# A change to a kernel

A Trainium2 kernel in Tile. Each change is traced through the code before it is run; then its result is given, and at the end why.

## The inputs

From the reference program:

~~~python
kernel_name = 'mk_macaron_d2_jaxref_r8_f4e529'
~~~

The reference program's inputs, by name, type and shape:

~~~text
L0_attn_x: float32 [8, 256, 128]
L0_attn_W_dq: float32 [128, 32]
L0_attn_W_uq: float32 [32, 128]
L0_attn_W_dkv: float32 [128, 32]
L0_attn_W_uk: float32 [32, 128]
L0_attn_W_uv: float32 [32, 128]
L0_attn_W_o: float32 [128, 128]
L0_ffn_norm_weight: float32 [128]
L0_ffn_router_weight: float32 [8, 128]
L0_ffn_gate_up_weight: float32 [8, 704, 128]
L0_ffn_down_weight: float32 [8, 128, 352]
L0_ffn_residual_alpha: float32 []
L1_attn_gate_W: float32 [1152, 128]
L1_attn_value_W: float32 [128, 128]
L1_attn_gamma: float32 [128]
L1_attn_beta: float32 [128]
L1_ffn_W_r: float32 [128, 128]
L1_ffn_W_k: float32 [128, 128]
L1_ffn_W_v: float32 [128, 128]
L1_ffn_mu_r: float32 [128]
L1_ffn_mu_k: float32 [128]
~~~

## The kernel

This version passes the check below.

~~~python
from contextlib import ExitStack
import concourse.bass as bass
import concourse.tile as tile
from concourse import mybir
from concourse.masks import make_identity
from concourse._compat import with_exitstack
F32 = mybir.dt.float32
BF16 = mybir.dt.bfloat16
AF = mybir.ActivationFunctionType
ALU = mybir.AluOpType
AX = mybir.AxisListType
PSUM = bass.MemoryType.PSUM
P = 128
NG = 4
GT = 4
S = 256
E = 8
HID = 352
CH = ((0, 128), (128, 128), (256, 96))
NH = 16
DK = 8
DC = 32
SHIFTS = (0, -32, -16, -4, -1, 1, 4, 16, 32)
PAD = 32
NEG = -1e30
LN_EPS = 1e-5
RMS_EPS = 1e-6
@with_exitstack
def tile_macaron(ctx: ExitStack, tc: tile.TileContext, a: dict, out: bass.AP):
    nc = tc.nc
    const = ctx.enter_context(tc.tile_pool(name="const", bufs=1))
    wk = ctx.enter_context(tc.tile_pool(name="wk", bufs=2))
    ps_tp = ctx.enter_context(tc.tile_pool(name="ps_tp", bufs=2, space=PSUM))
    def ctile(name, shape, dtype=F32):
        return const.tile(shape, dtype, tag=name, name=name)
    x = [ctile(f"x{g}", [P, GT, P]) for g in range(NG)]
    xv = a["x"].rearrange("(g t p) d -> g p t d", p=P, t=GT)
    nc.sync.dma_start(out=x[0], in_=xv[0])
    norm_w = ctile("norm_w", [P, 1])
    nc.scalar.dma_start(out=norm_w, in_=a["norm_w"])
    router = ctile("router", [P, E])
    nc.scalar.dma_start(out=router, in_=a["routerT"])
    ha = ctile("ha", [P, 1])
    nc.scalar.dma_start(out=ha, in_=a["alpha"].partition_broadcast(P))
    gu = [ctile(f"gu{e}", [P, 2 * HID]) for e in range(E)]
    dw = [ctile(f"dw{e}", [P, len(CH), P]) for e in range(E)]
    for e in range(E):
        nc.sync.dma_start(out=gu[e], in_=a["guT"][e])
        nc.scalar.dma_start(
            out=dw[e][:, 0:2, :], in_=a["dwT"][e, 0:256, :].rearrange("(c p) d -> p c d", p=P)
        )
        nc.scalar.dma_start(out=dw[e][0:96, 2, :], in_=a["dwT"][e, 256:352, :])
        if e < NG - 1:
            nc.sync.dma_start(out=x[e + 1], in_=xv[e + 1])
    wd = ctile("wd", [P, 2 * DC])
    nc.sync.dma_start(out=wd[:, 0:DC], in_=a["W_dq"])
    nc.sync.dma_start(out=wd[:, DC : 2 * DC], in_=a["W_dkv"])
    wu = ctile("wu", [2 * DC, P])
    nc.sync.dma_start(out=wu[0:DC, :], in_=a["W_uq"])
    nc.sync.dma_start(out=wu[DC : 2 * DC, :], in_=a["W_uk"])
    wuv = ctile("wuv", [2 * DC, P])
    nc.sync.dma_start(out=wuv[DC : 2 * DC, :], in_=a["W_uv"])
    wo = ctile("wo", [P, P])
    nc.sync.dma_start(out=wo, in_=a["W_o"])
    wr = ctile("wr", [P, P])
    nc.sync.dma_start(out=wr, in_=a["WrT"])
    wkk = ctile("wkk", [P, P])
    nc.sync.dma_start(out=wkk, in_=a["WkT"])
    wv = ctile("wv", [P, P])
    nc.sync.dma_start(out=wv, in_=a["WvT"])
    mu_r = ctile("mu_r", [P, 1])
    nc.sync.dma_start(out=mu_r, in_=a["mu_r"])
    mu_k = ctile("mu_k", [P, 1])
    nc.sync.dma_start(out=mu_k, in_=a["mu_k"])
    vw = ctile("vw", [P, P])
    nc.sync.dma_start(out=vw, in_=a["valueT"])
    gw = ctile("gw", [P, len(SHIFTS) * P])
    nc.sync.dma_start(out=gw, in_=a["gateT"])
    gamma = ctile("gamma", [P, P])
    nc.sync.dma_start(out=gamma, in_=a["gamma"].partition_broadcast(P))
    beta = ctile("beta", [P, P])
    nc.sync.dma_start(out=beta, in_=a["beta"].partition_broadcast(P))
    ident = ctile("ident", [P, P])
    make_identity(nc, ident)
    ident_b = ctile("ident_b", [P, P], BF16)
    nc.vector.tensor_copy(ident_b, ident)
    lower = ctile("lower", [P, E, E])
    nc.gpsimd.memset(lower, 1.0)
    nc.gpsimd.affine_select(
        out=lower, in_=lower, compare_op=ALU.is_gt, fill=0.0, base=0,
        pattern=[[1, E], [-1, E]], channel_multiplier=0,
    )
    mask_q = ctile("mask_q", [P, 4, P], BF16)
    nc.gpsimd.memset(mask_q, 0.0)
    nc.gpsimd.affine_select(
        out=mask_q, in_=mask_q, compare_op=ALU.is_ge, fill=NEG, base=0,
        pattern=[[0, 4], [-1, P]], channel_multiplier=1,
    )
    mask_k = ctile("mask_k", [P, 4, P], BF16)
    nc.gpsimd.memset(mask_k, 0.0)
    nc.gpsimd.affine_select(
        out=mask_k, in_=mask_k, compare_op=ALU.is_ge, fill=NEG, base=0,
        pattern=[[0, 4], [1, P]], channel_multiplier=-1,
    )
    onerow = ctile("onerow", [P, 1])
    nc.vector.tensor_reduce(
        out=onerow, in_=ident.rearrange("p (j r) -> p j r", r=32)[:, :, DK], axis=AX.X, op=ALU.add
    )
    nc.vector.tensor_scalar(ha, ha, -0.5, 2.0, ALU.max, ALU.min)
    nc.vector.tensor_scalar(ha, ha, 0.5, None, ALU.mult)
    wup = ctile("wup", [2 * DC, NH, 32])
    nc.gpsimd.memset(wup, 0.0)
    nc.vector.tensor_copy(wup[:, :, 0:DK], wu.rearrange("p (h d) -> p h d", d=DK))
    mpad = [[ctile(f"mpad{b}{q}", [P, 4, 4, 32]) for q in range(2)] for b in range(2)]
    for row in mpad:
        for m in row:
            nc.gpsimd.memset(m, 0.0)
    def stats(src, moe=False):
        st = wk.tile([P, GT, 6], F32, tag="st", name="st", bufs=3)
        mv = wk.tile([P, GT, 2], F32, tag="mv", name="mv", bufs=3)
        for t in range(GT):
            nc.vector.bn_stats(st[:, t, :], src[:, t, :])
        for t in range(GT):
            nc.vector.bn_aggr(mv[:, t, :], st[:, t, :])
        n = 2 if moe else 1
        vv = wk.tile([P, n, GT], F32, tag=f"vv{n}", name="vv", bufs=3)
        nc.vector.tensor_scalar(vv[:, 0, :], mv[:, :, 1], LN_EPS, None, ALU.add)
        if moe:
            nc.vector.tensor_scalar(
                vv[:, 1, :], mv[:, :, 1], 1.0 + RMS_EPS, LN_EPS * RMS_EPS, ALU.mult, ALU.add
            )
        sd = wk.tile([P, n, GT], F32, tag=f"sd{n}", name="sd", bufs=3)
        nc.scalar.activation(sd, vv, AF.Sqrt)
        rs = wk.tile([P, n, GT], F32, tag=f"rs{n}", name="rs", bufs=3)
        nc.vector.reciprocal(rs, sd)
        return mv, rs
    def normalise(dst, src, mv, rs, k=0):
        for t in range(GT):
            nc.vector.tensor_scalar(
                dst[:, t, :], src[:, t, :], mv[:, t, 0:1], rs[:, k, t : t + 1],
                ALU.subtract, ALU.mult,
            )
    def transposed(src, n=GT):
        pt = ps_tp.tile([P, GT, P], F32, tag="tp", name="pt")
        for t in range(n):
            nc.tensor.transpose(pt[:, t, :], src[:, t, :], ident)
        return pt
    def layer_norm_T(g):
        mv, rs = stats(x[g])
        y = wk.tile([P, GT, P], F32, tag="y", name="y")
        normalise(y, x[g], mv, rs)
        return transposed(y)
    def moe_prep(g):
        mv, rs = stats(x[g], moe=True)
        n = wk.tile([P, GT, P], F32, tag="n", name="n")
        normalise(n, x[g], mv, rs, 1)
        pt = transposed(n)
        nT = wk.tile([P, GT * P], F32, tag="nT", name="nT")
        nc.scalar.activation(nT, pt.rearrange("p t d -> p (t d)"), AF.Copy, scale=norm_w)
        y = wk.tile([P, GT, P], F32, tag="y", name="y")
        normalise(y, x[g], mv, rs, 0)
        nc.vector.scalar_tensor_tensor(x[g], y, 0.5, x[g], ALU.mult, ALU.add)
        pl = ps_tp.tile([P, GT, E], F32, tag="tp", name="pl")
        for t in range(GT):
            nc.tensor.matmul(
                pl[:, t, :], lhsT=nT[:, bass.ts(t, P)], rhs=router, start=True, stop=True
            )
        mx = wk.tile([P, GT, 1], F32, tag="mx", name="mx")
        nc.vector.tensor_reduce(out=mx, in_=pl, axis=AX.X, op=ALU.max)
        lg = wk.tile([P, GT, E], F32, tag="lg", name="lg")
        nc.vector.tensor_tensor(lg, pl, mx.to_broadcast([P, GT, E]), ALU.subtract)
        ex = wk.tile([P, GT, E], F32, tag="ex", name="ex")
        nc.scalar.activation(ex, lg, AF.Exp)
        shape = [P, GT, E, E]
        other = ex.unsqueeze(2).to_broadcast(shape)
        own = ex.unsqueeze(3).to_broadcast(shape)
        gt = wk.tile(shape, F32, tag="gt", name="gt")
        nc.vector.tensor_tensor(gt, other, own, ALU.is_gt)
        eq = wk.tile(shape, F32, tag="eq", name="eq")
        nc.vector.tensor_tensor(eq, other, own, ALU.is_equal)
        nc.vector.tensor_tensor(eq, eq, lower.unsqueeze(1).to_broadcast(shape), ALU.mult)
        nc.vector.tensor_tensor(gt, gt, eq, ALU.add)
        rank = wk.tile([P, GT, E], F32, tag="rank", name="rank")
        nc.vector.tensor_reduce(out=rank, in_=gt, axis=AX.X, op=ALU.add)
        top = wk.tile([P, GT, E], F32, tag="top", name="top")
        nc.vector.scalar_tensor_tensor(top, rank, 2.0, ex, ALU.is_lt, ALU.mult)
        sm = wk.tile([P, GT, 1], F32, tag="sm", name="sm")
        nc.vector.tensor_reduce(out=sm, in_=top, axis=AX.X, op=ALU.add)
        ri = wk.tile([P, GT, 1], F32, tag="ri", name="ri")
        nc.vector.reciprocal(ri, sm)
        nc.vector.tensor_scalar(ri, ri, ha, None, ALU.mult)
        comb = wk.tile([P, GT, E], F32, tag="comb", name="comb")
        nc.vector.tensor_tensor(comb, top, ri.to_broadcast([P, GT, E]), ALU.mult)
        return nT, comb
    def moe_body(g, prepared, ps):
        nT, comb = prepared
        def down(e, h):
            po = ps.tile([P, GT, P], F32, tag="dn", name="po", bufs=2)
            for t in range(GT):
                for c, (_, k) in enumerate(CH):
                    nc.tensor.matmul(
                        po[:, t, :], lhsT=h[:k, c, bass.ts(t, P)], rhs=dw[e][:k, c, :],
                        start=(c == 0), stop=(c == len(CH) - 1),
                    )
            for t in range(GT):
                nc.vector.scalar_tensor_tensor(
                    x[g][:, t, :], po[:, t, :], comb[:, t, e : e + 1], x[g][:, t, :],
                    ALU.mult, ALU.add,
                )
        before = None
        for e in range(E):
            h = wk.tile([P, len(CH), GT * P], F32, tag="w8", name="h")
            for c, (c0, k) in enumerate(CH):
                pg = ps.tile([P, GT * P], F32, tag="mm", name="pg", bufs=4)
                nc.tensor.matmul(
                    pg[:k, :], lhsT=gu[e][:, c0 : c0 + k], rhs=nT, start=True, stop=True
                )
                pu = ps.tile([P, GT * P], F32, tag="mm", name="pu", bufs=4)
                nc.tensor.matmul(
                    pu[:k, :], lhsT=gu[e][:, HID + c0 : HID + c0 + k], rhs=nT,
                    start=True, stop=True,
                )
                sg = wk.tile([P, GT * P], F32, tag="w1", name="sg", bufs=3)
                nc.scalar.activation(sg[:k, :], pg[:k, :], AF.Silu)
                nc.vector.tensor_tensor(h[:k, c, :], sg[:k, :], pu[:k, :], ALU.mult)
            if before is not None:
                down(*before)
            before = (e, h)
        down(*before)
    def attn_prep(g):
        pt = layer_norm_T(g)
        yT = wk.tile([P, GT * P], F32, tag="nT", name="yT")
        nc.scalar.copy(yT, pt.rearrange("p t d -> p (t d)"))
        return yT
    def attn_body(g, yT, ps):
        def proj():
            return ps_tp.tile([P, GT * P], F32, tag="tp", name="pj")
        pc = proj()
        nc.tensor.matmul(pc[: 2 * DC, :], lhsT=wd, rhs=yT, start=True, stop=True)
        cT = wk.tile([2 * DC, GT * P], F32, tag="cT", name="cT")
        nc.scalar.copy(cT, pc[: 2 * DC, :])
        qT = wk.tile([P, 4, GT * P], F32, tag="qT", name="qT")
        kT = wk.tile([P, 4, GT * P], F32, tag="kT", name="kT")
        for hg in range(4):
            pq = proj()
            nc.tensor.matmul(
                pq, lhsT=wup[0:DC, 4 * hg : 4 * hg + 4, :].rearrange("p j r -> p (j r)"),
                rhs=cT[0:DC, :], start=True, stop=True,
            )
            nc.scalar.copy(qT[:, hg, :], pq)
            pk = proj()
            nc.tensor.matmul(
                pk, lhsT=wup[DC : 2 * DC, 4 * hg : 4 * hg + 4, :].rearrange("p j r -> p (j r)"),
                rhs=cT[DC : 2 * DC, :], start=True, stop=True,
            )
            nc.vector.tensor_scalar(kT[:, hg, :], pk, onerow, None, ALU.add)
        va = wk.tile([P, GT, NH, 32], F32, tag="va", name="va")
        nc.gpsimd.memset(va[:, :, :, DK:32], 1.0)
        pv = proj()
        for t in range(GT):
            nc.tensor.matmul(
                pv[:, bass.ts(t, P)], lhsT=cT[DC : 2 * DC, bass.ts(t, P)],
                rhs=wuv[DC : 2 * DC, :], start=True, stop=True,
            )
        nc.vector.tensor_copy(
            va[:, :, :, 0:DK], pv.rearrange("p (t h d) -> p t h d", h=NH, d=DK)
        )
        def scores(jp, rows, rt, cols, ct, mask):
            sc = ps.tile([P, 2, 4, P], F32, tag="sc", name="sc", bufs=2)
            if mask is not None:
                for jj in range(2):
                    nc.tensor.matmul(sc[:, jj], lhsT=ident_b, rhs=mask, start=True, stop=False)
            for hg in range(4):
                for jj in range(2):
                    r = slice(32 * (2 * jp + jj), 32 * (2 * jp + jj) + 32)
                    nc.tensor.matmul(
                        sc[:, jj, hg, :],
                        lhsT=rows[r, hg, bass.ts(rt, P)], rhs=cols[r, hg, bass.ts(ct, P)],
                        start=(mask is None), stop=(mask is None or hg == 3),
                    )
            return sc
        def greatest(b):
            t0, t1 = 2 * b, 2 * b + 1
            m0, m1 = mpad[b]
            tmp = wk.tile([P, 2, 4, 4], F32, tag="mtmp", name="mtmp")
            for jp in range(2):
                js = slice(2 * jp, 2 * jp + 2)
                def take(dst, sc):
                    nc.vector.tensor_reduce(out=dst, in_=sc, axis=AX.X, op=ALU.max, negate=True)
                take(m0[:, :, js, DK].rearrange("p h j -> p j h"), scores(jp, qT, t0, kT, t0, mask_q))
                take(tmp[:, 0, js, :], scores(jp, qT, t1, kT, t0, None))
                take(tmp[:, 1, js, :], scores(jp, qT, t1, kT, t1, mask_q))
            nc.vector.tensor_tensor(
                m1[:, :, :, DK].rearrange("p h j -> p j h"), tmp[:, 0], tmp[:, 1], ALU.min
            )
            for h2 in range(2):
                pm = ps_tp.tile([P, 2, 2, P], F32, tag="tp", name="pm")
                for i in range(2):
                    for q in range(2):
                        nc.tensor.transpose(
                            pm[:, i, q, :],
                            mpad[b][q][:, 2 * h2 + i].rearrange("p j r -> p (j r)"), ident,
                        )
                dst = qT[:, 2 * h2 : 2 * h2 + 2, b * S : (b + 1) * S]
                nc.vector.tensor_tensor(
                    dst, dst, pm.rearrange("p i q n -> p i (q n)"), ALU.add
                )
        def attend(b):
            t0, t1 = 2 * b, 2 * b + 1
            po = ps.tile([P, 4, S], F32, tag="po", name="po", bufs=1)
            def probs(dst, jp, kt, qt, mask):
                sc = scores(jp, kT, kt, qT, qt, mask)
                nc.scalar.activation(dst, sc, AF.Exp, scale=DK ** -0.5)
            def values(jp, ep0, ep1):
                for hg in range(4):
                    for t, ep, q in ((t0, ep0, slice(0, S)), (t1, ep1, slice(P, S))):
                        for jj in range(2):
                            j = 2 * jp + jj
                            nc.tensor.matmul(
                                po[32 * j : 32 * j + 32, hg, q],
                                lhsT=va[:, t, 4 * hg + j, :], rhs=ep[:, jj, hg, :],
                                start=(t == t0), stop=(t == t1),
                            )
            waiting = None
            for jp in range(2):
                ep0 = wk.tile([P, 2, 4, S], F32, tag="w8", name="ep0")
                ep1 = wk.tile([P, 2, 4, P], F32, tag="ep1", name="ep1")
                probs(ep0[:, :, :, 0:P], jp, t0, t0, mask_k)
                probs(ep0[:, :, :, P:S], jp, t0, t1, None)
                if waiting is not None:
                    values(*waiting)
                probs(ep1, jp, t1, t1, mask_k)
                waiting = (jp, ep0, ep1)
            values(*waiting)
            av = wk.tile([P, 4, S], F32, tag="av", name="av")
            nc.scalar.copy(av[:, 0:2, :], po[:, 0:2, :])
            nc.vector.tensor_copy(av[:, 2:4, :], po[:, 2:4, :])
            return av
        def project(b, av):
            o = wk.tile([P, 2, P], F32, tag="o", name="o")
            for q in range(2):
                pa = transposed(av[:, :, bass.ts(q, P)]).rearrange("p h (j r) -> p h j r", r=32)
                ri = wk.tile([P, 4, 4, 1], F32, tag="rden", name="rden")
                nc.vector.reciprocal(ri, pa[:, :, :, DK : DK + 1])
                nc.vector.tensor_tensor(
                    o[:, q, :].rearrange("p (h j d) -> p h j d", h=4, d=DK), pa[:, :, :, 0:DK],
                    ri.to_broadcast([P, 4, 4, DK]), ALU.mult,
                )
            pt = transposed(o, 2)
            oT = wk.tile([P, 2, P], F32, tag="oT", name="oT")
            nc.scalar.copy(oT, pt[:, 0:2, :])
            pr = ps_tp.tile([P, 2, P], F32, tag="tp", name="pr")
            for q in range(2):
                nc.tensor.matmul(pr[:, q, :], lhsT=oT[:, q, :], rhs=wo, start=True, stop=True)
            dst = x[g][:, 2 * b : 2 * b + 2, :]
            nc.vector.tensor_tensor(dst, dst, pr, ALU.add)
        greatest(0)
        greatest(1)
        av0 = attend(0)
        av1 = attend(1)
        project(0, av0)
        project(1, av1)
    def mix_prep(g):
        pt = layer_norm_T(g)
        yT = wk.tile([P, 2, S + 1], F32, tag="w6", name="yTs")
        nc.gpsimd.memset(yT[:, :, 0:1], 0.0)
        nc.scalar.copy(yT[:, :, 1 : S + 1], pt.rearrange("p (b t) d -> p b (t d)", b=2))
        now, prev = yT[:, :, 1 : S + 1], yT[:, :, 0:S]
        df = wk.tile([P, 2, S], F32, tag="w5", name="df")
        nc.gpsimd.tensor_tensor(df, now, prev, ALU.subtract)
        xk = wk.tile([P, 2, S], F32, tag="xk", name="xk")
        nc.vector.scalar_tensor_tensor(xk, df, mu_k, prev, ALU.mult, ALU.add)
        xr = wk.tile([P, 2, S], F32, tag="xr", name="xr")
        nc.vector.scalar_tensor_tensor(xr, df, mu_r, prev, ALU.mult, ALU.add)
        return xk, xr
    def mix_body(g, prepared, ps):
        xk, xr = (t.rearrange("p b s -> p (b s)") for t in prepared)
        pk = ps.tile([P, GT * P], F32, tag="mm", name="pk", bufs=4)
        nc.tensor.matmul(pk, lhsT=wkk, rhs=xk, start=True, stop=True)
        pr = ps.tile([P, GT, P], F32, tag="mm", name="pr", bufs=4)
        for t in range(GT):
            nc.tensor.matmul(pr[:, t, :], lhsT=xr[:, bass.ts(t, P)], rhs=wr, start=True, stop=True)
        rk = wk.tile([P, GT * P], F32, tag="w1", name="rk", bufs=3)
        nc.scalar.activation(rk, pk, AF.Relu)
        ka = wk.tile([P, GT * P], F32, tag="w2", name="ka")
        nc.gpsimd.tensor_tensor(ka, rk, rk, ALU.mult)
        r = wk.tile([P, GT, P], F32, tag="w4", name="r")
        nc.scalar.activation(r, pr, AF.Sigmoid)
        pv = ps.tile([P, GT, P], F32, tag="dn", name="pv", bufs=2)
        for t in range(GT):
            nc.tensor.matmul(pv[:, t, :], lhsT=ka[:, bass.ts(t, P)], rhs=wv, start=True, stop=True)
        rv = wk.tile([P, GT, P], F32, tag="w3", name="rv")
        nc.vector.scalar_tensor_tensor(rv, pv, 0.5, r, ALU.mult, ALU.mult)
        nc.gpsimd.tensor_tensor(x[g], x[g], rv, ALU.add)
    def mix_out(g, prepared, ps):
        mix_body(g, prepared, ps)
        nc.sync.dma_start(out=out.rearrange("(g t p) d -> g p t d", p=P, t=GT)[g], in_=x[g])
    def shift_prep(g):
        pt = layer_norm_T(g)
        yT = wk.tile([P, GT * P], F32, tag="nT", name="yT")
        nc.scalar.copy(yT, pt.rearrange("p t d -> p (t d)"))
        return yT
    def shift_body(g, yT, ps):
        pv = ps.tile([P, 2, S], F32, tag="mm", name="pv", bufs=4)
        nc.tensor.matmul(
            pv.rearrange("p b s -> p (b s)"), lhsT=vw, rhs=yT, start=True, stop=True
        )
        vT = wk.tile([P, 2, S + 2 * PAD], F32, tag="w6", name="vT")
        nc.scalar.copy(vT[:, :, PAD : PAD + S], pv)
        nc.scalar.copy(vT[:, :, 0:PAD], pv[:, :, S - PAD : S])
        nc.scalar.copy(vT[:, :, PAD + S : 2 * PAD + S], pv[:, :, 0:PAD])
        acc = {}
        for n, s in enumerate(SHIFTS):
            pg = ps.tile([P, 2, S], F32, tag="mm", name="pgt", bufs=4)
            nc.tensor.matmul(
                pg.rearrange("p b s -> p (b s)"), lhsT=gw[:, bass.ts(n, P)], rhs=yT,
                start=True, stop=True,
            )
            gs = wk.tile([P, 2, S], F32, tag="w1", name="gs", bufs=3)
            nc.scalar.activation(gs, pg, AF.Sigmoid)
            on = "gpsimd" if n % 3 == 1 else "vector"
            eng = getattr(nc, on)
            shifted = vT[:, :, PAD + s : PAD + s + S]
            if on not in acc:
                acc[on] = wk.tile([P, 2, S], F32, tag="w4" if on == "vector" else "w5", name=f"acc_{on}")
                eng.tensor_tensor(acc[on], gs, shifted, ALU.mult)
            else:
                pd = wk.tile([P, 2, S], F32, tag="w2" if on == "vector" else "w3", name=f"pd_{on}")
                eng.tensor_tensor(pd, gs, shifted, ALU.mult)
                eng.tensor_tensor(acc[on], acc[on], pd, ALU.add)
        nc.vector.tensor_tensor(acc["vector"], acc["vector"], acc["gpsimd"], ALU.add)
        po = ps.tile([P, GT, P], F32, tag="dn", name="po", bufs=2)
        flat = acc["vector"].rearrange("p b s -> p (b s)")
        for t in range(GT):
            nc.tensor.transpose(po[:, t, :], flat[:, bass.ts(t, P)], ident)
        mv, rs = stats(po)
        z = wk.tile([P, GT, P], F32, tag="y", name="z")
        normalise(z, po, mv, rs)
        shape = [P, GT, P]
        nc.gpsimd.tensor_tensor(x[g], x[g], beta.unsqueeze(1).to_broadcast(shape), ALU.add)
        nc.vector.tensor_tensor(z, z, gamma.unsqueeze(1).to_broadcast(shape), ALU.mult)
        nc.vector.tensor_tensor(x[g], x[g], z, ALU.add)
    stages = [
        (moe_prep, moe_body),
        (attn_prep, attn_body),
        (moe_prep, moe_body),
        (mix_prep, mix_body),
        (shift_prep, shift_body),
        (mix_prep, mix_out),
    ]
    todo = [(s, g) for s in range(len(stages)) for g in range(NG)]
    ready = stages[0][0](0)
    pool = None
    for i, (s, g) in enumerate(todo):
        now = ready
        if i + 1 < len(todo):
            s1, g1 = todo[i + 1]
            ready = stages[s1][0](g1)
        if g == 0 and s in (0, 1, 2):
            if pool is not None:
                pool.close()
            pool = ExitStack()
            ps = pool.enter_context(tc.tile_pool(name=f"ps{s}", bufs=2, space=PSUM))
        stages[s][1](g, now, ps)
    pool.close()
def kernel(**inputs):
    import numpy as np
    import concourse.bacc as bacc
    from concourse.bass_utils import run_bass_kernel_spmd
    def given(name):
        return np.asarray(inputs[name])
    host = {
        "x": given("L0_attn_x").reshape(-1, P),
        "W_dq": given("L0_attn_W_dq"),
        "W_dkv": given("L0_attn_W_dkv"),
        "W_uq": given("L0_attn_W_uq"),
        "W_uk": given("L0_attn_W_uk"),
        "W_uv": given("L0_attn_W_uv"),
        "W_o": given("L0_attn_W_o"),
        "norm_w": given("L0_ffn_norm_weight").reshape(P, 1),
        "routerT": given("L0_ffn_router_weight").T,
        "guT": given("L0_ffn_gate_up_weight").transpose(0, 2, 1),
        "dwT": given("L0_ffn_down_weight").transpose(0, 2, 1),
        "alpha": given("L0_ffn_residual_alpha").reshape(1),
        "gateT": given("L1_attn_gate_W").T,
        "valueT": given("L1_attn_value_W").T,
        "gamma": given("L1_attn_gamma"),
        "beta": given("L1_attn_beta"),
        "WrT": given("L1_ffn_W_r").T,
        "WkT": given("L1_ffn_W_k").T,
        "WvT": given("L1_ffn_W_v").T,
        "mu_r": given("L1_ffn_mu_r").reshape(P, 1),
        "mu_k": given("L1_ffn_mu_k").reshape(P, 1),
    }
    nc = bacc.Bacc("TRN2", target_bir_lowering=False, num_devices=1)
    arrays, args = {}, {}
    for name, v in host.items():
        v = np.ascontiguousarray(v)
        arrays[f"in_{name}"] = v
        args[name] = nc.dram_tensor(
            f"in_{name}", v.shape, mybir.dt.from_np(v.dtype), kind="ExternalInput"
        ).ap()
    out = nc.dram_tensor("out_0", (NG * GT * P, P), F32, kind="ExternalOutput").ap()
    with tile.TileContext(nc) as tc:
        tile_macaron(tc, args, out)
    r = run_bass_kernel_spmd(nc, [arrays], core_ids=[0])
    return r.results[0]["out_0"].reshape(8, S, P)
~~~

## The check

Each version is built for the chip and then run in the instruction-level simulator with its race detector on. The run must end, and the outputs must be finite and agree with the reference within bounds. A version can fail by a data race, a semaphore race, a deadlock, NaN or inf, wrong values, a read of memory that it has not written, or a refusal by the build. The simulator fills memory that was never written with NaN and refuses most reads of bytes that still belong to an earlier tile. Tile gives a tile its slot at its first write; tiles of one tag take their slots in the order in which the code first writes them, while other ready work may be reordered; a deadlock over slots is found when the kernel is built. The race detector takes semaphore waits and drains, with what follows from them, as order. Queue order serves between TensorE's matmuls and transposes, except in the row-tile case below; on another engine it does not order a compute instruction's write after an earlier compute instruction's read, whatever the distance. It also counts as data races, when nothing orders them, two engines on one PSUM bank and 32-partition quadrant, reads included; two matmuls from different row tiles of one tiling mode into one bank and quadrant; and two Pool instructions in which different Q7 cores both read or both write the same 16 partitions, the cores being counted from each operand's start partition. A wait on an engine's compute instruction covers its earlier compute instructions. Most reads of SBUF or PSUM bytes last written under another tensor's name are refused, padding included.

## Change 1, to the kernel above

~~~diff
--- before.py
+++ after.py
@@ -6,17 +6,25 @@
 from concourse._compat import with_exitstack
 F32 = mybir.dt.float32
 BF16 = mybir.dt.bfloat16
+F16 = mybir.dt.float16
+I32 = mybir.dt.int32
+U32 = mybir.dt.uint32
 AF = mybir.ActivationFunctionType
 ALU = mybir.AluOpType
 AX = mybir.AxisListType
 PSUM = bass.MemoryType.PSUM
+DRAM = bass.MemoryType.DRAM
 P = 128
 NG = 4
 GT = 4
 S = 256
 E = 8
 HID = 352
-CH = ((0, 128), (128, 128), (256, 96))
+NT = NG * GT
+NS = 39
+HC = (0, 128, 224)
+FAR = 8192.0
+ROUND = float(2**23)
 NH = 16
 DK = 8
 DC = 32
@@ -31,6 +39,7 @@
     const = ctx.enter_context(tc.tile_pool(name="const", bufs=1))
     wk = ctx.enter_context(tc.tile_pool(name="wk", bufs=2))
     ps_tp = ctx.enter_context(tc.tile_pool(name="ps_tp", bufs=2, space=PSUM))
+    dram = ctx.enter_context(tc.tile_pool(name="dram", bufs=1, space=DRAM))
     def ctile(name, shape, dtype=F32):
         return const.tile(shape, dtype, tag=name, name=name)
     x = [ctile(f"x{g}", [P, GT, P]) for g in range(NG)]
@@ -42,16 +51,17 @@
     nc.scalar.dma_start(out=router, in_=a["routerT"])
     ha = ctile("ha", [P, 1])
     nc.scalar.dma_start(out=ha, in_=a["alpha"].partition_broadcast(P))
-    gu = [ctile(f"gu{e}", [P, 2 * HID]) for e in range(E)]
-    dw = [ctile(f"dw{e}", [P, len(CH), P]) for e in range(E)]
+    gu = ctile("gu", [P, E, 2 * HID])
+    dw = ctile("dw", [P, E, len(HC), P])
+    nc.gpsimd.memset(dw[0:32, :, 2, :], 0.0)
+    for g in range(1, NG):
+        nc.sync.dma_start(out=x[g], in_=xv[g])
     for e in range(E):
-        nc.sync.dma_start(out=gu[e], in_=a["guT"][e])
+        nc.sync.dma_start(out=gu[:, e, :], in_=a["guT"][e])
         nc.scalar.dma_start(
-            out=dw[e][:, 0:2, :], in_=a["dwT"][e, 0:256, :].rearrange("(c p) d -> p c d", p=P)
-        )
-        nc.scalar.dma_start(out=dw[e][0:96, 2, :], in_=a["dwT"][e, 256:352, :])
-        if e < NG - 1:
-            nc.sync.dma_start(out=x[e + 1], in_=xv[e + 1])
+            out=dw[:, e, 0:2, :], in_=a["dwT"][e, 0:256, :].rearrange("(c p) d -> p c d", p=P)
+        )
+        nc.scalar.dma_start(out=dw[32:P, e, 2, :], in_=a["dwT"][e, 256:352, :])
     wd = ctile("wd", [P, 2 * DC])
     nc.sync.dma_start(out=wd[:, 0:DC], in_=a["W_dq"])
     nc.sync.dma_start(out=wd[:, DC : 2 * DC], in_=a["W_dkv"])
@@ -84,12 +94,43 @@
     make_identity(nc, ident)
     ident_b = ctile("ident_b", [P, P], BF16)
     nc.vector.tensor_copy(ident_b, ident)
-    lower = ctile("lower", [P, E, E])
-    nc.gpsimd.memset(lower, 1.0)
+    before = ctile("before", [P, P], BF16)
+    nc.gpsimd.memset(before, 1.0)
     nc.gpsimd.affine_select(
-        out=lower, in_=lower, compare_op=ALU.is_gt, fill=0.0, base=0,
-        pattern=[[1, E], [-1, E]], channel_multiplier=0,
-    )
+        out=before, in_=before, compare_op=ALU.is_gt, fill=0.0, base=0,
+        pattern=[[1, P]], channel_multiplier=-1,
+    )
+    ones_b = ctile("ones_b", [P, P], BF16)
+    nc.gpsimd.memset(ones_b, 1.0)
+    same_e = ctile("same_e", [P, E], BF16)
+    with nc.allow_low_precision("zeros and ones"):
+        nc.vector.tensor_reduce(
+            out=same_e, in_=ident.rearrange("p (t e) -> p e t", e=E), axis=AX.X, op=ALU.add
+        )
+    earlier = ctile("earlier", [P, NT, E], BF16)
+    nc.gpsimd.tensor_copy(earlier, same_e.unsqueeze(1).to_broadcast([P, NT, E]))
+    nc.gpsimd.affine_select(
+        out=earlier, in_=earlier, compare_op=ALU.is_gt, fill=0.0, base=0,
+        pattern=[[E, NT], [0, E]], channel_multiplier=-1,
+    )
+    iota_r = ctile("iota_r", [P, P], F16)
+    nc.gpsimd.iota(
+        iota_r, pattern=[[1, P]], base=0, channel_multiplier=0, allow_small_or_imprecise_dtypes=True
+    )
+    iota_t = ctile("iota_t", [P, NS])
+    nc.gpsimd.iota(
+        iota_t, pattern=[[1, NS]], base=0, channel_multiplier=0, allow_small_or_imprecise_dtypes=True
+    )
+    iota_e = ctile("iota_e", [P, E])
+    nc.gpsimd.iota(
+        iota_e, pattern=[[1, E]], base=0, channel_multiplier=0, allow_small_or_imprecise_dtypes=True
+    )
+    tok1 = ctile("tok1", [P, NT])
+    nc.gpsimd.iota(
+        tok1, pattern=[[P, NT]], base=1, channel_multiplier=1, allow_small_or_imprecise_dtypes=True
+    )
+    one8 = ctile("one8", [P, E])
+    nc.vector.memset(one8, 1.0)
     mask_q = ctile("mask_q", [P, 4, P], BF16)
     nc.gpsimd.memset(mask_q, 0.0)
     nc.gpsimd.affine_select(
@@ -150,10 +191,13 @@
         y = wk.tile([P, GT, P], F32, tag="y", name="y")
         normalise(y, x[g], mv, rs)
         return transposed(y)
-    def moe_prep(g):
+    def moe_route(g, r):
         mv, rs = stats(x[g], moe=True)
         n = wk.tile([P, GT, P], F32, tag="n", name="n")
         normalise(n, x[g], mv, rs, 1)
+        nc.sync.dma_start(
+            out=r["rows"].rearrange("(g t p) d -> g p t d", p=P, t=GT)[g], in_=n
+        )
         pt = transposed(n)
         nT = wk.tile([P, GT * P], F32, tag="nT", name="nT")
         nc.scalar.activation(nT, pt.rearrange("p t d -> p (t d)"), AF.Copy, scale=norm_w)
@@ -171,62 +215,187 @@
         nc.vector.tensor_tensor(lg, pl, mx.to_broadcast([P, GT, E]), ALU.subtract)
         ex = wk.tile([P, GT, E], F32, tag="ex", name="ex")
         nc.scalar.activation(ex, lg, AF.Exp)
-        shape = [P, GT, E, E]
-        other = ex.unsqueeze(2).to_broadcast(shape)
-        own = ex.unsqueeze(3).to_broadcast(shape)
-        gt = wk.tile(shape, F32, tag="gt", name="gt")
-        nc.vector.tensor_tensor(gt, other, own, ALU.is_gt)
-        eq = wk.tile(shape, F32, tag="eq", name="eq")
-        nc.vector.tensor_tensor(eq, other, own, ALU.is_equal)
-        nc.vector.tensor_tensor(eq, eq, lower.unsqueeze(1).to_broadcast(shape), ALU.mult)
-        nc.vector.tensor_tensor(gt, gt, eq, ALU.add)
-        rank = wk.tile([P, GT, E], F32, tag="rank", name="rank")
-        nc.vector.tensor_reduce(out=rank, in_=gt, axis=AX.X, op=ALU.add)
-        top = wk.tile([P, GT, E], F32, tag="top", name="top")
-        nc.vector.scalar_tensor_tensor(top, rank, 2.0, ex, ALU.is_lt, ALU.mult)
-        sm = wk.tile([P, GT, 1], F32, tag="sm", name="sm")
-        nc.vector.tensor_reduce(out=sm, in_=top, axis=AX.X, op=ALU.add)
-        ri = wk.tile([P, GT, 1], F32, tag="ri", name="ri")
+        for t in range(GT):
+            i = GT * g + t
+            nc.vector.max(r["top"][:, i, :], ex[:, t, :])
+            nc.vector.max_index(r["which"][:, i, :], r["top"][:, i, :], ex[:, t, :])
+    def moe_plan(r, ps):
+        top, which = r["top"], r["which"]
+        sm = wk.tile([P, NT, 1], F32, tag="sm", name="sm")
+        nc.vector.tensor_tensor(sm, top[:, :, 0:1], top[:, :, 1:2], ALU.add)
+        ri = wk.tile([P, NT, 1], F32, tag="ri", name="ri")
         nc.vector.reciprocal(ri, sm)
         nc.vector.tensor_scalar(ri, ri, ha, None, ALU.mult)
-        comb = wk.tile([P, GT, E], F32, tag="comb", name="comb")
-        nc.vector.tensor_tensor(comb, top, ri.to_broadcast([P, GT, E]), ALU.mult)
-        return nT, comb
-    def moe_body(g, prepared, ps):
-        nT, comb = prepared
-        def down(e, h):
-            po = ps.tile([P, GT, P], F32, tag="dn", name="po", bufs=2)
-            for t in range(GT):
-                for c, (_, k) in enumerate(CH):
-                    nc.tensor.matmul(
-                        po[:, t, :], lhsT=h[:k, c, bass.ts(t, P)], rhs=dw[e][:k, c, :],
-                        start=(c == 0), stop=(c == len(CH) - 1),
-                    )
+        nc.vector.tensor_tensor(r["w"], top[:, :, 0:2], ri.to_broadcast([P, NT, 2]), ALU.mult)
+        wf = wk.tile([P, 2, NT, 1], F32, tag="wf", name="wf")
+        nc.vector.tensor_copy(wf, which[:, :, 0:2].rearrange("p t c -> p c t").unsqueeze(3))
+        shape = [P, 2, NT, E]
+        oh = wk.tile(shape, F32, tag="oh", name="oh")
+        nc.vector.tensor_tensor(
+            oh, wf.to_broadcast(shape), iota_e.unsqueeze(1).unsqueeze(1).to_broadcast(shape),
+            ALU.is_equal,
+        )
+        m = wk.tile([P, NT * E], BF16, tag="m", name="m")
+        nc.vector.tensor_tensor(
+            m.rearrange("p (t e) -> p t e", e=E), oh[:, 0], oh[:, 1], ALU.add
+        )
+        pc = ps_tp.tile([P, P], F32, tag="tp", name="pc")
+        nc.tensor.matmul(pc, lhsT=m, rhs=ones_b, start=True, stop=True)
+        sums = wk.tile([P, P], BF16, tag="sums", name="sums")
+        nc.scalar.copy(sums, pc)
+        pn = ps_tp.tile([P, E], F32, tag="tp", name="pn")
+        nc.tensor.matmul(pn, lhsT=sums, rhs=same_e, start=True, stop=True)
+        pp = ps.tile([P, NT, E], F32, tag="dn", name="pp", bufs=1)
+        flat = pp.rearrange("p t e -> p (t e)")
+        nc.tensor.matmul(flat, lhsT=before, rhs=m, start=True, stop=False)
+        nc.tensor.matmul(
+            flat, lhsT=sums, rhs=earlier.rearrange("p t e -> p (t e)"), start=False, stop=True
+        )
+        nt = wk.tile([P, E], F32, tag="nt", name="nt")
+        nc.vector.tensor_scalar(nt, pn, 63.5, 1.0 / P, ALU.add, ALU.mult)
+        nc.vector.tensor_scalar(nt, nt, ROUND, ROUND, ALU.add, ALU.subtract)
+        end = wk.tile([P, E], F32, tag="end", name="end")
+        nc.vector.tensor_tensor_scan(end, one8, nt, 0.0, ALU.mult, ALU.add)
+        base = wk.tile([P, E], F32, tag="base", name="base")
+        nc.vector.tensor_tensor(base, end, nt, ALU.subtract)
+        nc.vector.tensor_scalar(base, base, float(P), None, ALU.mult)
+        le = wk.tile([1, NS, E - 1], F32, tag="le", name="le")
+        nc.vector.tensor_tensor(
+            le, iota_t[0:1, :].unsqueeze(2).to_broadcast([1, NS, E - 1]),
+            end[0:1, 0 : E - 1].unsqueeze(1).to_broadcast([1, NS, E - 1]), ALU.is_ge,
+        )
+        ef = wk.tile([1, NS], F32, tag="ef", name="ef")
+        nc.vector.tensor_reduce(out=ef, in_=le, axis=AX.X, op=ALU.add)
+        nc.vector.tensor_copy(r["expert"], ef)
+        slot = wk.tile([P, NT, E], F32, tag="slot", name="slot")
+        nc.vector.tensor_tensor(
+            slot, pp, base.unsqueeze(1).to_broadcast([P, NT, E]), ALU.add
+        )
+        nc.vector.tensor_tensor(
+            oh, oh, slot.unsqueeze(1).to_broadcast(shape), ALU.mult
+        )
+        s = wk.tile([P, 2 * NT], F32, tag="s", name="s")
+        nc.vector.tensor_reduce(
+            out=s, in_=oh.rearrange("p c t e -> p (c t) e"), axis=AX.X, op=ALU.add
+        )
+        tl = wk.tile([P, 2 * NT], F32, tag="tl", name="tl")
+        nc.vector.tensor_scalar(tl, s, -63.5, 1.0 / P, ALU.add, ALU.mult)
+        nc.vector.tensor_scalar(tl, tl, ROUND, ROUND, ALU.add, ALU.subtract)
+        row = wk.tile([P, 2 * NT], F32, tag="row", name="row")
+        nc.vector.scalar_tensor_tensor(row, tl, -float(P), s, ALU.mult, ALU.add)
+        pi = ps.tile([P, 2, NS], F32, tag="h", name="pi", bufs=1)
+        for c in range(2):
+            for t in range(NT):
+                i = NT * c + t
+                at = wk.tile([P, P], F16, tag="at", name="at", bufs=3)
+                nc.vector.tensor_scalar(at, iota_r, row[:, i : i + 1], None, ALU.is_equal)
+                val = wk.tile([P, NS], F16, tag="val", name="val", bufs=3)
+                nc.vector.tensor_scalar(
+                    val, iota_t, tl[:, i : i + 1], tok1[:, t : t + 1], ALU.is_equal, ALU.mult
+                )
+                nc.tensor.matmul(
+                    pi[:, c, :], lhsT=at, rhs=val, start=(t == 0), stop=(t == NT - 1)
+                )
+        both = wk.tile([P, NS], F32, tag="both", name="both")
+        nc.vector.tensor_reduce(
+            out=both, in_=pi.rearrange("p c s -> p s c"), axis=AX.X, op=ALU.add
+        )
+        nc.vector.tensor_scalar(r["take"], both, -1.0, 0.0, ALU.add, ALU.max)
+        second = wk.tile([P, NS], F32, tag="second", name="second")
+        nc.vector.tensor_scalar(second, pi[:, 1, :], 0.0, float(NT * P), ALU.is_gt, ALU.mult)
+        none = wk.tile([P, NS], F32, tag="none", name="none")
+        nc.vector.tensor_scalar(none, both, 0.0, FAR, ALU.is_equal, ALU.mult)
+        nc.vector.scalar_tensor_tensor(second, both, -1.0, second, ALU.add, ALU.add)
+        nc.vector.tensor_tensor(r["put"], second, none, ALU.add)
+    def moe_experts(r, ps):
+        held = {}
+        def fetch(b):
+            k = min(4, NS - 4 * b)
+            xs = wk.tile([P, GT, P], F32, tag="w1", name="xs", bufs=3)
+            for j in range(k):
+                i = 4 * b + j
+                nc.gpsimd.indirect_dma_start(
+                    out=xs[:, j, :], out_offset=None, in_=r["rows"],
+                    in_offset=bass.IndirectOffsetOnAxis(ap=r["take"][:, i : i + 1], axis=0),
+                )
+            pt = transposed(xs, k)
+            nT = wk.tile([P, GT * P], F32, tag="nT", name="nT")
+            nc.scalar.activation(
+                nT[:, : k * P], pt.rearrange("p t d -> p (t d)")[:, : k * P], AF.Copy, scale=norm_w
+            )
+            held[b] = nT
+        def up(i):
+            nT = held[i // 4][:, bass.ts(i % 4, P)]
+            e = nc.tensor.value_load(r["expert"][0:1, i : i + 1], min_val=0, max_val=E - 1)
+            w = gu[:, bass.ds(e, 1), :].rearrange("p o h -> p (o h)")
+            pg = ps.tile([P, HID], F32, tag="g", name="pg")
+            nc.tensor.matmul(pg, lhsT=nT, rhs=w[:, 0:HID], start=True, stop=True)
+            pu = ps.tile([P, HID], F32, tag="u", name="pu")
+            nc.tensor.matmul(pu, lhsT=nT, rhs=w[:, HID : 2 * HID], start=True, stop=True)
+            sg = wk.tile([P, HID], F32, tag="w3", name="sg")
+            nc.scalar.activation(sg, pg, AF.Silu)
+            h = wk.tile([P, HID], F32, tag="w4", name="h")
+            nc.vector.tensor_tensor(h, sg, pu, ALU.mult)
+            return e, h
+        def turn(e, h):
+            ph = ps.tile([P, len(HC), P], F32, tag="h", name="ph", bufs=1)
+            for c, c0 in enumerate(HC):
+                nc.tensor.transpose(ph[:, c, :], h[:, c0 : c0 + P], ident)
+            hT = wk.tile([P, len(HC), P], F32, tag="w5", name="hT")
+            nc.scalar.copy(hT, ph)
+            return e, hT
+        def down(i, e, hT):
+            po = ps.tile([P, P], F32, tag="dn", name="po", bufs=1)
+            w = dw[:, bass.ds(e, 1), :, :].rearrange("p o c d -> p (o c) d")
+            for c in range(len(HC)):
+                nc.tensor.matmul(
+                    po, lhsT=hT[:, c, :], rhs=w[:, c, :], start=(c == 0), stop=(c == len(HC) - 1)
+                )
+            ys = wk.tile([P, P], F32, tag="ys", name="ys", bufs=3)
+            nc.vector.tensor_copy(ys, po)
+            return nc.gpsimd.indirect_dma_start(
+                out=r["back"], in_=ys, in_offset=None,
+                out_offset=bass.IndirectOffsetOnAxis(ap=r["put"][:, i : i + 1], axis=0),
+                bounds_check=2 * NT * P - 1, oob_is_err=False,
+            )
+        fetch(0)
+        upped, turned = {}, {}
+        for i in range(NS + 2):
+            if i % 4 == 0 and i + 4 < NS:
+                fetch(i // 4 + 1)
+            if i < NS:
+                upped[i] = up(i)
+            if 0 <= i - 1 < NS:
+                turned[i - 1] = turn(*upped.pop(i - 1))
+            if i - 2 >= 0:
+                down(i - 2, *turned.pop(i - 2))
+    def moe_add(g, r):
+        src = r["back"].rearrange("(c g t p) d -> g c p t d", c=2, p=P, t=GT)
+        for c in range(2):
+            back = wk.tile([P, GT, P], F32, tag="w2", name="back")
+            nc.sync.dma_start(out=back, in_=src[g, c])
             for t in range(GT):
                 nc.vector.scalar_tensor_tensor(
-                    x[g][:, t, :], po[:, t, :], comb[:, t, e : e + 1], x[g][:, t, :],
+                    x[g][:, t, :], back[:, t, :], r["w"][:, GT * g + t, c : c + 1], x[g][:, t, :],
                     ALU.mult, ALU.add,
                 )
-        before = None
-        for e in range(E):
-            h = wk.tile([P, len(CH), GT * P], F32, tag="w8", name="h")
-            for c, (c0, k) in enumerate(CH):
-                pg = ps.tile([P, GT * P], F32, tag="mm", name="pg", bufs=4)
-                nc.tensor.matmul(
-                    pg[:k, :], lhsT=gu[e][:, c0 : c0 + k], rhs=nT, start=True, stop=True
-                )
-                pu = ps.tile([P, GT * P], F32, tag="mm", name="pu", bufs=4)
-                nc.tensor.matmul(
-                    pu[:k, :], lhsT=gu[e][:, HID + c0 : HID + c0 + k], rhs=nT,
-                    start=True, stop=True,
-                )
-                sg = wk.tile([P, GT * P], F32, tag="w1", name="sg", bufs=3)
-                nc.scalar.activation(sg[:k, :], pg[:k, :], AF.Silu)
-                nc.vector.tensor_tensor(h[:k, c, :], sg[:k, :], pu[:k, :], ALU.mult)
-            if before is not None:
-                down(*before)
-            before = (e, h)
-        down(*before)
+    def moe(n):
+        r = {
+            "rows": dram.tile([NT * P, P], F32, name=f"rows{n}", tag=f"rows{n}"),
+            "back": dram.tile([2 * NT * P, P], F32, name=f"back{n}", tag=f"back{n}"),
+        }
+        for name, shape, dtype in (
+            ("top", [P, NT, 8], F32), ("which", [P, NT, 8], U32), ("w", [P, NT, 2], F32),
+            ("take", [P, NS], U32), ("put", [P, NS], U32), ("expert", [1, NS], I32),
+        ):
+            r[name] = ctile(f"{name}{n}", shape, dtype)
+        with tc.tile_pool(name=f"psm{n}", bufs=2, space=PSUM) as ps:
+            for g in range(NG):
+                moe_route(g, r)
+            moe_plan(r, ps)
+            moe_experts(r, ps)
+        for g in range(NG):
+            moe_add(g, r)
     def attn_prep(g):
         pt = layer_norm_T(g)
         yT = wk.tile([P, GT * P], F32, tag="nT", name="yT")
@@ -237,7 +406,7 @@
             return ps_tp.tile([P, GT * P], F32, tag="tp", name="pj")
         pc = proj()
         nc.tensor.matmul(pc[: 2 * DC, :], lhsT=wd, rhs=yT, start=True, stop=True)
-        cT = wk.tile([2 * DC, GT * P], F32, tag="cT", name="cT")
+        cT = wk.tile([2 * DC, GT * P], F32, tag="xk", name="cT")
         nc.scalar.copy(cT, pc[: 2 * DC, :])
         qT = wk.tile([P, 4, GT * P], F32, tag="qT", name="qT")
         kT = wk.tile([P, 4, GT * P], F32, tag="kT", name="kT")
@@ -254,7 +423,7 @@
                 rhs=cT[DC : 2 * DC, :], start=True, stop=True,
             )
             nc.vector.tensor_scalar(kT[:, hg, :], pk, onerow, None, ALU.add)
-        va = wk.tile([P, GT, NH, 32], F32, tag="va", name="va")
+        va = wk.tile([P, GT, NH, 32], F32, tag="va", name="va", bufs=1)
         nc.gpsimd.memset(va[:, :, :, DK:32], 1.0)
         pv = proj()
         for t in range(GT):
@@ -440,29 +609,20 @@
         nc.gpsimd.tensor_tensor(x[g], x[g], beta.unsqueeze(1).to_broadcast(shape), ALU.add)
         nc.vector.tensor_tensor(z, z, gamma.unsqueeze(1).to_broadcast(shape), ALU.mult)
         nc.vector.tensor_tensor(x[g], x[g], z, ALU.add)
-    stages = [
-        (moe_prep, moe_body),
-        (attn_prep, attn_body),
-        (moe_prep, moe_body),
-        (mix_prep, mix_body),
-        (shift_prep, shift_body),
-        (mix_prep, mix_out),
-    ]
-    todo = [(s, g) for s in range(len(stages)) for g in range(NG)]
-    ready = stages[0][0](0)
-    pool = None
-    for i, (s, g) in enumerate(todo):
-        now = ready
-        if i + 1 < len(todo):
-            s1, g1 = todo[i + 1]
-            ready = stages[s1][0](g1)
-        if g == 0 and s in (0, 1, 2):
-            if pool is not None:
-                pool.close()
-            pool = ExitStack()
-            ps = pool.enter_context(tc.tile_pool(name=f"ps{s}", bufs=2, space=PSUM))
-        stages[s][1](g, now, ps)
-    pool.close()
+    def stages(name, *parts):
+        todo = [(part, g) for part in parts for g in range(NG)]
+        with tc.tile_pool(name=name, bufs=2, space=PSUM) as ps:
+            ready = todo[0][0][0](0)
+            for i, ((_, body), g) in enumerate(todo):
+                now = ready
+                if i + 1 < len(todo):
+                    (prep, _), g1 = todo[i + 1]
+                    ready = prep(g1)
+                body(g, now, ps)
+    moe(0)
+    stages("psa", (attn_prep, attn_body))
+    moe(1)
+    stages("pst", (mix_prep, mix_body), (shift_prep, shift_body), (mix_prep, mix_out))
 def kernel(**inputs):
     import numpy as np
     import concourse.bacc as bacc
~~~

### Trace

1. The hunks in order.
   - Header: `CH` is replaced by `HC`, and `NT=16`, `NS=39`, `FAR=8192`, `ROUND=2**23` and new dtypes appear.
   - Pools and weights: a DRAM pool is added, `gu` and `dw` become single tiles, and `dw[0:32, :, 2, :]` is zeroed.
   - Constants: `before`, `ones_b`, `same_e`, `earlier`, four iotas and `one8`.
   - `moe_prep` becomes `moe_route`, with a store to `rows` and `max`/`max_index` into `top` and `which`.
   - `moe_plan` computes slots, `take`, `put` and `expert`, using PSUM tags tp, dn and h.
   - `moe_experts` gathers, runs 39 tiles and scatters to `back`; `moe_add` reads `back`.
   - Attention: `cT` moves to tag xk and `va` gets one slot. The stage driver is rewritten with pools psm0, psa, psm1 and pst.

2. Does PSUM hold it? psm has g 2 banks, u 2, dn 1 and h 1, plus `ps_tp` 2: eight. psa has sc 2x2 and po 2, plus 2: eight. pst has mm 4 and dn 2, plus 2: eight. The largest new operand is `ph`, 3x128x4 = 1536 bytes, inside one bank. This closes.

3. Does SBUF hold it? Tiles are rounded up to 32 bytes.
   - const: x 8192, gu 22528, dw 12288, mpad 8192, gw 4608, wup 2048, masks 2048. Nine 512-byte weight or parameter tiles give 4608, ident 512, wd 256, and the three 128-column bf16 tiles 768. earlier and iota_r are 512, iota_t 160, tok1 64, and eight small tiles 256. That comes to 67040, or 67072 with one8 counted. The two MoE calls add 2x(512+512+128+160+160+160) = 3264, total 70336.
   - wk: statistics 960; y, n, nT 12288; mx, lg, ex 576; planning tags 10144; w1 6144; w2 to w5 16384; ys 1536; xk, xr 8192; qT, kT 32768; va 8192; mtmp 256; w8 16384; ep1 8192; av 8192; o, rden, oT 4224; w6 5120. The sum is 139552.
   - Together 209888, against about 208 KiB. It fits by about 2,900 bytes.

4. Is the third chunk right? `HC[2] = 224` transposes h columns 224..351. Rows 0..31 meet the zeros of `dw[0:32, :, 2, :]`, and rows 32..127 meet weights 256..351 from the DMA into `dw[32:P, e, 2, :]`. Every byte of dw is written.

5. Does the count work? `before[p', p]` is 1 for p > p'. `earlier[8t'+e', t, e]` needs e = e' and 8t - 8t' - e' > 0, true exactly for t' < t. `pp` is therefore the number of earlier tokens of the same expert, starting at 0. `sums` reaches at most 128, exact in bf16. `pi` carries token numbers up to 2048, exact in f16. Both accumulation groups in `pi` run one after the other in the bank, and the second's start clears bits only, so the first group's data stay.

6. Is 39 enough tiles? The ceilings sum to at most (4096 + 8*127)/128 = 39.9, so 39. The fetches run at i = 0, 4, ..., 32, giving b = 1..9. The last has k = 3, and `transposed(xs, 3)` reads only those three. At i = 4b, `held[b]` and `held[b+1]` fill the two nT slots and b-1 has no later reader. This closes without a slot cycle.

7. Does the rounding for `nt` hold? `pn + 63.5` over 128: n=0 gives 0.496, n=1 gives 0.504, n=128 gives 1.496. Adding 2^23 lands at or above 2^23, where the fp32 spacing is 1. Results are 0, 1, 1. Correct.

8. Does the same constant hold for `tl`? The lines are `tensor_scalar(tl, s, -63.5, 1.0 / P, ALU.add, ALU.mult)` and `tensor_scalar(tl, tl, ROUND, ROUND, ALU.add, ALU.subtract)`.
   - Last region, s = 4095: 31.496 becomes 31. Right.
   - Middle, s = 128: 64.5/128 = 0.504 becomes 1. s = 127 gives 0.496, which becomes 0. Right.
   - First, s = 0: -63.5/128 = -0.49609375. The sum is 8388607.50390625, below 2^23, where fp32 spacing is 0.5. The neighbours are 8388607.5 and 8388608, and the nearer is 8388607.5. Subtracting gives -0.5, not 0.
   The Trainium skill's VectorE page states fp32 compute, so the sum rounds on that grid. For s = 31: -32.5/128 = -0.2539, again -0.5. For s = 32: -31.5/128 = -0.246, becoming 0. Slots 0 to 31 therefore get tl = -0.5.

9. Do slots 0..31 occur? The first nonempty expert has base 0 and its ranks begin at 0. Some expert receives at least 512 of 4096 assignments, and nothing shifts s away from 0; the first nonempty expert would need fewer than 32 tokens for even part of the range to stay unused. Slot 0 is used for any input.

10. What follows for such an assignment? `val` compares `iota_t` (0..38) with -0.5, so it is zero throughout. `both` at tile 0, row s stays 0. `take` becomes max(-1, 0) = 0, a legal row. `put` becomes -1 + 8192 = 8191, above `2 * NT * P - 1` = 4095, so the scatter drops it. No other slot names that token and choice, so its row of `back` is never written.

11. Who else writes `back`? Only the scatters in `down`. `moe_add` loads all of it with `nc.sync.dma_start(out=back, in_=src[g, c])`. The unwritten rows hold the NaN fill of never-written memory, and this load reads them, before `scalar_tensor_tensor` adds the rows times w into `x[g]`. Attention then spreads it.

12. Remaining places, briefly. `rows` is fully stored over g = 0..3 before any gather, and Tile tracks it. `ys` has three slots, and their releases wait for the scatter. GpSimd receives no PSUM operand in the new lines. `same_e` is reduced under `allow_low_precision`.

13. Weighing: space, banks, counting and fetch order close. The rounding of negative values is certain on every schedule and leaves rows of `back` unwritten. The forecast is that the first sign is the NaN fill reaching `x`; the same event is a read of unwritten DRAM, so that label is the nearest alternative.

Verdict before the run: it produces NaN or inf (chance of passing: 4 in 100).

### Result

The version produced NaN or inf.

~~~text
NonfiniteError: back0_188 has 2432 nan elements, 3.7109375%
~~~

## Trying a fix

Steps 8 to 11 found this. In `back0_188`, 2432 elements are 19 rows of 128, and 3.7109375% makes the load one of 512 rows; likely the other 13 of the 32 lost slots lie elsewhere. A repair can keep the rounding sum of `tl` on a spacing of 1.

~~~diff
--- before.py
+++ after.py
@@ -25,5 +25,5 @@
 HC = (0, 128, 224)
 FAR = 8192.0
-ROUND = float(2**23)
+ROUND = float(3 * 2**22)
 NH = 16
 DK = 8
~~~

`ROUND` becomes 12582912, midway between 2^23 and 2^24, so small negative and positive addends both round to whole numbers. Slots 0 to 127 get `tl` = 0, and `nt` keeps 0, 1, 1 for counts 0, 1, 128. No tile or instruction is added. Every assignment then has one slot and its row of `back` is written. The remaining risk is a race or wrong value in the parts that never ran past the NaN, such as the second MoE call. Chance of passing: 86 in 100.

The patched version passed the check.

The pass confirms that `ROUND` was the fault: with one constant changed, both MoE calls complete with finite outputs and no reported race. The patch cures the fault and gives up no part of the change. It serves `nt` and `tl` alike, so no other place needs mending. The placing of the other 13 rows stays a guess, and the patched version was not run on a chip.

## Why change 1 failed

The deciding rule is fp32 spacing, with fp32 compute stated by the Trainium skill's VectorE page: adding a constant rounds to the nearest whole number only if the sum stays where the spacing is 1. The original kernel had no slots, and its dense expert loop had no row of `back` to lose. A chip would be harmed too: the unwritten rows of `back` would hold stale DRAM contents and enter `x[g]` (not run).

The trace in hindsight. The forecast was right, and by the real cause. Step 8 decided it, with steps 10 and 11 following the dropped rows to the load.

False in step 8: "Last region, s = 4095"; with 39 tiles the last slot is 4991, which gives 38.496 and rounds to 38. False in step 13: "the first sign is the NaN fill reaching `x`"; the message names `back0`, before the addition.

Step 12 asserts "Tile tracks it" without giving a ground; the pass of the patched version agrees with it. The trace also never asks whether each load of `back` waits for all the scatters. The patched version passed with no dependency added by hand, so the check found no race there in that run. Neither run tests the chip's stale contents.

To carry over. When a kernel rounds by adding and subtracting a large constant, test the smallest and the largest input by hand: the sum must stay between 2^23 and 2^24. With 2^23 as the constant, the smallest input decides. A negative value lands below 2^23, where fp32 keeps halves, and here a half matched no tile index.
